# A change to a kernel

A Trainium2 kernel in raw Bass. Each change is traced through the code before it is run; then its result is given, and at the end why.

## The inputs

From the reference program:

~~~python
kernel_name = 'mk_decoder_preln_d2_seqx_r4_310a38'
~~~

The reference program's inputs, by name, type and shape:

~~~text
x: float32 [2, 1024, 256]
ctx_1024: float32 [2, 154, 256]
mask_SxS2_bk0: bool [1024, 154]
L0_attn_norm_g: float32 [256]
L0_attn_norm_b: float32 [256]
L0_attn_qw: float32 [256, 256]
L0_attn_kw: float32 [256, 256]
L0_attn_vw: float32 [256, 256]
L0_attn_ow: float32 [256, 256]
L0_attn_ob: float32 [256]
L0_attn_ffn_norm_g: float32 [256]
L0_attn_ffn_norm_b: float32 [256]
L0_attn_w1: float32 [512, 256]
L0_attn_b1: float32 [512]
L0_attn_w2: float32 [256, 512]
L0_attn_b2: float32 [256]
L0_xattn_w_q: float32 [256, 256]
L0_xattn_w_k: float32 [256, 256]
L0_xattn_w_v: float32 [256, 256]
L0_xattn_w_o: float32 [256, 256]
L0_ffn_rhs: float32 [256, 256]
L1_attn_Wq: float32 [256, 256]
L1_attn_Wk: float32 [256, 256]
L1_attn_Wv: float32 [256, 512]
L1_attn_Wg: float32 [256, 512]
L1_attn_gk_w1: float32 [256, 16]
L1_attn_gk_w2: float32 [16, 256]
L1_attn_gk_b: float32 [256]
L1_attn_Wo: float32 [512, 256]
L1_attn_rms_w: float32 [128]
L1_xattn_wq: float32 [256, 256]
L1_xattn_wk: float32 [256, 256]
L1_xattn_wv: float32 [256, 256]
L1_xattn_wo: float32 [256, 256]
L1_ffn_w1: float32 [1024, 256]
L1_ffn_conv_w: float32 [1024, 1, 3]
L1_ffn_conv_b: float32 [1024]
L1_ffn_w2: float32 [256, 1024]
~~~

## The kernel

This version passes the check below. Parts that the changes do not touch are left out, as marked.

~~~python
from contextlib import ExitStack
import math
import numpy as np
import concourse.bass as bass
from concourse import mybir
F32 = mybir.dt.float32
BF16 = mybir.dt.bfloat16
U8 = mybir.dt.uint8
ALU = mybir.AluOpType
ACT = mybir.ActivationFunctionType
AXX = mybir.AxisListType.X
P = 128
B, T, D = 2, 1024, 256
N = B * T
NT = N // P
BLK = 512
NB = N // BLK
SUB = BLK // P
KD = D // P
# ... lines 20 to 25 left out
GH, GK, GV = 4, 64, 128
LR = 16
# ... lines 28 to 34 left out
ONE = 1
# ... lines 36 to 64 left out
    c["causal"] = np.tile(p[:, None] <= p[None, :], (1, 4))
# ... lines 66 to 70 left out
        par = (at + np.arange(w)) // CTX
# ... lines 72 to 83 left out
class Space:
    pass
class Chain:
    def __init__(self, eng, sem):
        self.eng, self.sem, self.base, self.n, self.off = eng, sem, 0, 0, 0
    def begin(self, i, per):
        self.per, self.n, self.off = per, 0, i * per
    def link(self, ins):
        self.n += 1
        ins.then_inc(self.sem, 1)
        self.eng.wait_ge(self.sem, self.off + (self.base + self.n) + ONE)
    def end(self, trips=1):
        assert self.n == self.per, (self.n, self.per)
        self.base += self.per * trips
        self.n, self.off = 0, 0
# ... lines 99 to 111 left out
def tokens(i, s=0, n=1, width=D):
    return bass.ds(i * (SUB * width) + s * width, n * width)
def normalise(nc, R, dve, i, xn, last_sem):
    for s in range(SUB):
        ins = nc.vector.tensor_scalar(
            xn[:, s * D:(s + 1) * D], R.x[:, tokens(i, s)],
            R.mv[:, bass.ds(i * (2 * SUB) + 2 * s, 1)], R.rstd[:, bass.ds(i * SUB + s, 1)],
            ALU.subtract, ALU.mult)
    ins.then_inc(last_sem, 1)
def turn(nc, ps, xn, ident, last_sem, bank0=0):
    for k in range(KD):
        for s in range(SUB):
            ins = nc.tensor.transpose(ps[:, bank0 + k, s * P:(s + 1) * P],
                                      xn[:, s * D + k * P:s * D + (k + 1) * P], ident)
    ins.then_inc(last_sem, 1)
def carried(eng, sem):
    eng.sem_inc(sem, 1)
def block_stats(nc, R, chain, carrier, i):
    carried(chain.eng, carrier)
    for s in range(SUB):
        ins = nc.vector.bn_stats(R.st[:, 6 * s:6 * s + 6], R.x[:, tokens(i, s)])
    chain.link(ins)
    carried(chain.eng, carrier)
    for s in range(SUB):
        ins = nc.vector.bn_aggr(R.st_mv[:, 2 * s:2 * s + 2], R.st[:, 6 * s:6 * s + 6])
    chain.link(ins)
    chain.link(nc.vector.tensor_scalar(R.mv[:, bass.ds(i * (2 * SUB), 2 * SUB)], R.st_mv[:, :], 1.0, None, ALU.mult))
def rstd_stage(nc, R, name, loaded=False):
    R.sem.next_stage()
    with ExitStack() as ctx:
        var_ready = R.sem(f"{name}_var_ready")
        own = R.sem(f"{name}_own")
# ... lines 144 to 158 left out
def load_stage(nc, R, A):
    R.sem.next_stage()
    with ExitStack() as ctx:
        own = R.sem("load_own")
        shift_rows = ctx.enter_context(nc.sbuf_tensor("shift_rows", [16, 4 * PAIR], F32))
        carrier = R.sem("load_carrier")
# ... lines 165 to 168 left out
            nc.gpsimd.tensor_copy(R.ident_b[:, :], R.t["ident"][:, :])
# ... lines 170 to 188 left out
def affine_stage(nc, R, name, gn):
    R.sem.next_stage()
    with ExitStack() as ctx:
        def sem(n):
            return (R.sem(f"{name}_{n}"))
        def sb(n, w):
            return ctx.enter_context(nc.sbuf_tensor(f"{name}_{n}", [P, w], F32))
        own, moments_ready, groups_ready, var_ready, rstd_ready = (
            sem(n) for n in ("own", "moments_ready", "groups_ready", "var_ready", "rstd_ready"))
        cmv, gin, gm, tmp, gr = sb("cmv", 8), sb("gin", 8), sb("gm", 8), sb("tmp", 4), sb("gr", 4)
        ps = ctx.enter_context(nc.psum_tensor(f"{name}_ps", [P, 512], F32))
# ... lines 200 to 237 left out
def to_channels_stage(nc, R):
    R.sem.next_stage()
    with ExitStack() as ctx:
        def sem(n):
            return (R.sem(f"ch_{n}"))
        xn_ready, y_saved, turned, xt_saved, own, carrier = (sem(n) for n in ("xn_ready", "y_saved", "turned", "xt_saved", "own", "carrier"))
        xn = ctx.enter_context(nc.sbuf_tensor("ch_xn", [P, SUB * D], F32))
        ps = ctx.enter_context(nc.psum_tensor("ch_ps", [P, 2, 512], F32))
# ... lines 246 to 280 left out
def retention_stage(nc, R):
    R.sem.next_stage()
    with ExitStack() as ctx:
        def sem(n):
            return (R.sem(f"ret_{n}"))
        def sb(n, w):
            return ctx.enter_context(nc.sbuf_tensor(f"ret_{n}", [P, w], F32))
# ... lines 288 to 292 left out
        qt, qsq, qd = sb("qt", KD * BLK), sb("qsq", KD * BLK), sb("qd", KD * BLK)
# ... lines 294 to 298 left out
        ot, ynew, state, upd = sb("ot", D), sb("ynew", D), sb("state", D), sb("upd", D)
        ones = sb("ones", 1)
        ps = ctx.enter_context(nc.psum_tensor("ret_ps", [P, 8, 512], F32))
        KV, Y, O, U = 4, 5, 6, 7
        W = R.t
# ... lines 304 to 322 left out
                chain.link(nc.vector.tensor_scalar(state[:, :], state[:, :], W["keep"][:, bass.ds(i, 1)], None, ALU.mult))
# ... lines 324 to 460 left out
                        ins = nc.tensor.transpose(ps[:, Y, k * P:(k + 1) * P], ynew[:, k * P:(k + 1) * P], W["ident"][:, :])
# ... lines 462 to 488 left out
def ffn_stage(nc, R):
    R.sem.next_stage()
    with ExitStack() as ctx:
        def sem(n):
            return (R.sem(f"ffn_{n}"))
        def sb(n, w):
            return ctx.enter_context(nc.sbuf_tensor(f"ffn_{n}", [P, w], F32))
        xg_ready, h_ready, act_ready, out_ready, xy_added, x_done, own, carrier = (
            sem(n) for n in "xg_ready h_ready act_ready out_ready xy_added x_done own carrier".split())
        xg, hs = sb("xg", KD * BLK), sb("hs", 4 * BLK)
        ps = ctx.enter_context(nc.psum_tensor("ffn_ps", [P, 8, 512], F32))
        W = R.t
# ... lines 501 to 529 left out
                        ins = nc.tensor.matmul(ps[:, m, :], W["w1"][:, k * F1 + m * P:k * F1 + (m + 1) * P],
                                               xg[:, k * BLK:(k + 1) * BLK], start=(k == 0), stop=(k == KD - 1))
# ... lines 532 to 549 left out
        ins = nc.vector.tensor_tensor(R.x[:, tokens(i, s)], ps[:, banks[s], 0:D], R.x[:, tokens(i, s)], ALU.add)
# ... lines 551 to 558 left out
def xattn_stage(nc, R, layer):
    zero_mask = layer == 0
    L = f"xa{layer}_"
    R.sem.next_stage()
    with ExitStack() as ctx:
        def sem(n):
            return (R.sem(L + n))
        def sb(n, w, dt=F32):
            return ctx.enter_context(nc.sbuf_tensor(L + n, [P, w], dt))
# ... lines 568 to 575 left out
        xn, xt, cs = sb("xn", SUB * D), sb("xt", KD * BLK), sb("cs", KD * PAIR)
        qt, kb, vb = ([sb(f"{n}{kk}", w) for kk in range(KD)] for n, w in (("qt", BLK), ("kb", 4 * PAIR), ("vb", 3 * P)))
# ... lines 578 to 580 left out
        rd, ot = sb("rd", BLK), sb("ot", KD * BLK)
# ... lines 582 to 586 left out
        ps = ctx.enter_context(nc.psum_tensor(L + "ps", [P, 8, 512], F32))
        OD = 3
        V_B, K_B, Q_B = 5, 6, 7
        W = R.t
# ... lines 591 to 594 left out
        def schedule(eng):
            def unit(i, kk, first=False, last=False):
                for st in UNITS[kk]:
                    letter, n = st[0], int(st[1:] or 0)
                    if letter in "XQMP":
                        ii, half = i + kk, 1 - kk
                        if last:
                            continue
                    elif letter in "NO":
                        ii, half = i - 1 + kk, 1 - kk
                        if first:
                            continue
                    else:
                        ii, half = i, kk
                    yield letter, n, ii, half, ii * 2 + half
            for st in PROLOGUE:
                yield st[0], int(st[1:] or 0), 0, 0, 0
            yield from unit(0, 0, first=True)
            with eng.Fori(0, NB - 1) as i:
                yield from unit(i, 1)
                yield from unit(i + 1, 0)
            yield from unit(NB - 1, 1, last=True)
            for st in EPILOGUE:
                yield st[0], int(st[1:] or 0), NB - 1, 1, NB * 2 - 1
        @block.vector
        def _(dve):
# ... lines 621 to 630 left out
            for st, n, i, kk, u in schedule(dve):
# ... lines 632 to 672 left out
                elif st in ("T", "F") and zero_mask:
# ... lines 674 to 679 left out
                    for t in [n - 2] if st == "T" and n >= 2 else [10, 11] if st == "F" else []:
                        wd, part = MT[t // 4], slice((t % 4) * BLK, (t % 4 + 1) * BLK)
# ... lines 682 to 815 left out
        def _(act):
            for st, n, i, kk, u in schedule(act):
# ... lines 818 to 824 left out
                elif st == "M" and zero_mask:
                    act.wait_ge(sc_ready, u * 8 + n + 1 + ONE)
                    act.wait_ge(sc_made, u * 8 + max(n - 2, 0) + ONE)
                    nc.scalar.activation(sc_sb[n % 3][:, :].rearrange("p (g k) -> p g k", g=2), ps[:, 5:7, 0:PAIR], ACT.Copy).then_inc(sc_copied, 1)
                elif st == "P":
                    act.wait_ge(mt_ready, u + 1 + ONE)
                    nc.scalar.activation(mt[0:16, :], ps[0:16, Q_B, 0:256].bitcast(BF16), ACT.Copy).then_inc(mt_saved, 1)
                elif st == "T" and n > 0 or st == "F":
                    t = n - 1 if st == "T" else 11
                    wd, part = MT[t // 4], slice((t % 4) * BLK, (t % 4 + 1) * BLK)
# ... lines 835 to 841 left out
                    nc.scalar.activation(to[0:wd, part], ps[0:wd, t % 3, :], ACT.Exp).then_inc(e_ready, 1)
def int8_stage(nc, R):
    R.sem.next_stage()
    with ExitStack() as ctx:
        def sem(n):
            return (R.sem(f"i8_{n}"))
        def sb(n, w, dt=F32):
            return ctx.enter_context(nc.sbuf_tensor(f"i8_{n}", [P, w], dt))
        (rs_ready, rs_row_ready, wq_ready, xq_ready, turned, xt_saved, out_ready, x_done, own, carrier) = (
            sem(n) for n in "rs_ready rs_row_ready wq_ready xq_ready turned xt_saved out_ready x_done own carrier".split())
        wmax, wrow, wf, wq = sb("wmax", KD), sb("wrow", D), sb("wf", KD * D), sb("wq", KD * D, BF16)
        winv = sb("winv", D)
        xn, am, ri, ls = sb("xn", SUB * D), sb("am", SUB), sb("ri", SUB), sb("ls", SUB)
        xq, xt, sc = sb("xq", SUB * D, BF16), sb("xt", KD * BLK, BF16), sb("sc", SUB * D)
        ps = ctx.enter_context(nc.psum_tensor("i8_ps", [P, 8, 512], F32))
        W = R.t
# ... lines 858 to 860 left out
        def _(dve):
# ... lines 862 to 866 left out
            dve.sem_inc(rs_ready, 1)
# ... lines 868 to 875 left out
            dve.sem_inc(wq_ready, 1)
            chain.link(nc.vector.memset(am[:, :], 0.0))
            chain.end()
            with dve.Fori(0, NB) as i:
# ... lines 880 to 889 left out
                dve.wait_ge(turned, i + ONE)
                for s in range(SUB):
                    chain.link(nc.vector.tensor_scalar(xn[:, s * D:(s + 1) * D], xn[:, s * D:(s + 1) * D], ri[:, s:s + 1], MAGIC, ALU.mult, ALU.add))
                nc.vector.tensor_scalar(xq[:, :], xn[:, :], -MAGIC, None, ALU.add).then_inc(xq_ready, 1)
# ... lines 894 to 896 left out
                for s in range(SUB):
                    ins = nc.vector.tensor_tensor(R.x[:, tokens(i, s)], sc[:, s * D:(s + 1) * D], R.x[:, tokens(i, s)], ALU.add)
                chain.link(ins)
                block_stats(nc, R, chain, carrier, i)
                dve.sem_inc(x_done, 1)
                chain.end(NB)
        @block.tensor
        def _(pe):
            pe.wait_ge(rs_ready, 1 + ONE)
            for k in range(KD):
                ins = nc.tensor.matmul(ps[:, 2, k * P:(k + 1) * P], wmax[:, k:k + 1].to_broadcast([P, P]), W["ident"][:, :], start=True, stop=True)
            ins.then_inc(rs_row_ready, 1)
            pe.wait_ge(wq_ready, 1 + ONE)
            with pe.Fori(0, NB) as i:
                pe.wait_ge(xq_ready, i + 1 + ONE)
                pe.wait_ge(xt_saved, i + ONE)
                for k in range(KD):
                    for s in range(SUB):
                        ins = nc.tensor.transpose(xtp[k][:, s * P:(s + 1) * P], xq[:, s * D + k * P:s * D + (k + 1) * P], R.ident_b[:, :])
                ins.then_inc(turned, 1)
                pe.wait_ge(xt_saved, i + 1 + ONE)
                pe.wait_ge(x_done, i + ONE)
                for s in range(SUB):
                    for k in range(KD):
                        ins = nc.tensor.matmul(ps[:, 4 + s, 0:D], xt[:, k * BLK + s * P:k * BLK + (s + 1) * P], wq[:, k * D:(k + 1) * D],
                                               start=(k == 0), stop=(k == KD - 1))
                ins.then_inc(out_ready, 1)
        @block.scalar
        def _(act):
            with act.Fori(0, NB) as i:
                act.wait_ge(turned, i + 1 + ONE)
                act.wait_ge(out_ready, i + ONE)
# ... lines 929 to 934 stand in the diff
        def sem(n):
# ... lines 936 to 1159 stand in the diff
        def sem(n):
            return (R.sem(f"bn_{n}"))
        def sb(n, w, dt=F32):
            return ctx.enter_context(nc.sbuf_tensor(f"bn_{n}", [P, w], dt))
        S = Space()
        (S.sums_ready, S.mean_ready, S.w_ready, S.xn_ready, S.xq_ready, S.turned, S.xt_saved, S.sr_ready, S.own,
         S.h_mm, S.hs_ready, S.t0_ready, S.conv_ready, S.e_ready, S.f_ready, S.tr_mm, S.r_ready, S.r_saved, S.q_ready,
         S.qt_mm, S.qt_saved, S.out_mm, S.x_done, S.pool_own) = (
            sem(n) for n in (
                "sums_ready mean_ready w_ready xn_ready xq_ready turned xt_saved sr_ready own h_mm hs_ready t0_ready "
                "conv_ready e_ready f_ready tr_mm r_ready r_saved q_ready qt_mm qt_saved out_mm x_done pool_own").split())
        w1q, w2q = sb("w1q", KD * FH, BF16), sb("w2q", NC * D, BF16)
        HX = N + 2
        xq_t, srow = sb("xq_t", KD * HX, BF16), sb("srow", HX)
        ps = ctx.enter_context(nc.psum_tensor("bn_ps", [P, 8, 512], F32))
        W = R.t
        ws, wm, winv = sb("ws", 2), sb("wm", 2), sb("winv", 2)
        with ExitStack() as ctx1:
            def sb1(n, w, dt=F32):
                return ctx1.enter_context(nc.sbuf_tensor(f"bn_{n}", [P, w], dt))
            wf = sb1("wf", KD * FH)
            xn, xq, am, sc, ri = sb1("xn", SUB * D), sb1("xq", SUB * D, BF16), sb1("am", SUB), sb1("sc", SUB), sb1("ri", SUB)
            with nc.Block() as block:
                @block.vector
                def _(dve):
                    chain = Chain(dve, S.own)
                    chain.begin(0, 13)
                    for n in range(2):
                        chain.link(nc.vector.tensor_reduce(ws[:, n:n + 1], W[f"bw{n + 1}"][:, :], AXX, ALU.add, apply_absolute_value=True))
                    dve.sem_inc(S.sums_ready, 1)
# ... lines 1190 to 1194 left out
                    for n, wq in enumerate((w1q, w2q)):
# ... lines 1196 to 1201 left out
                    with dve.Fori(0, NB) as i:
# ... lines 1203 to 1211 left out
                        dve.wait_ge(S.turned, i + ONE)
# ... lines 1213 to 1217 left out
                        nc.vector.tensor_scalar(xq[:, :], xn[:, :], -MAGIC, None, ALU.add).then_inc(S.xq_ready, 1)
                        chain.end(NB)
                @block.tensor
                def _(pe):
                    pe.wait_ge(S.sums_ready, 1 + ONE)
                    nc.tensor.matmul(ps[:, 7, 0:2], W["ones"][:, :], ws[:, :], start=True, stop=True).then_inc(S.mean_ready, 1)
                    with pe.Fori(0, NB) as i:
                        pe.wait_ge(S.xq_ready, i + 1 + ONE)
                        pe.wait_ge(S.xt_saved, i + ONE)
# ... lines 1227 to 1230 left out
                        ins.then_inc(S.turned, 1)
                        for s in range(SUB):
                            ins = nc.tensor.matmul(ps[:, 2, s * P:(s + 1) * P], sc[:, s:s + 1].to_broadcast([P, P]), W["ident"][:, :], start=True, stop=True)
                        ins.then_inc(S.sr_ready, 1)
                @block.scalar
                def _(act):
                    with act.Fori(0, NB) as i:
                        act.wait_ge(S.own, 3 + ONE)
                        act.wait_ge(S.turned, i + 1 + ONE)
# ... lines 1240 to 1242 left out
                        nc.scalar.activation(srow[:, bass.ds(i * BLK + 1, BLK)], ps[:, 2, :], ACT.Copy).then_inc(S.xt_saved, 1)
        hs, t0, ex = sb("hs", BLK + 2), [sb("t0", BLK), sb("t1", BLK)], sb("ex", BLK)
# ... lines 1245 to 1305 left out
                            ins = nc.tensor.transpose(ps[:, 2 + c // 4, (c % 4) * P:(c % 4 + 1) * P], f[:, c * BLK + s * P:c * BLK + (s + 1) * P], W["ident"][:, :])
# ... lines 1307 to 1339 left out
def program(nc, A, out, stages=99, only=None):
    R = Space()
    with ExitStack() as ctx:
        def sb(n, w, dt=F32):
            return ctx.enter_context(nc.sbuf_tensor(n, [P, w], dt))
        R.x, R.mv, R.rv, R.rstd = sb("x_res", NT * D), sb("mv", 2 * NT), sb("rv", NT), sb("rstd", NT)
        R.st, R.st_mv = sb("st", 6 * SUB), sb("st_mv", 2 * SUB)
        R.order = [n for n in A if n not in ("x", "shift_rows")]
        R.t = {n: sb(f"w_{n}", A[n].shape[1], A[n].dtype) for n in R.order}
        R.eps = R.t["eps"]
        R.ident_b, R.shift_rows = sb("ident_b", P, BF16), sb("shift_rows_b", 4 * PAIR, BF16)
        R.sem = Semaphores(nc)
        R.s_x, R.s_c, R.s_w = (ctx.enter_context(nc.semaphore(n)) for n in ("x_loaded", "first_loaded", "weights_loaded"))
        R.all_w = 16 * (len(R.order) - len(FIRST) + 1)
# ... lines 1354 to 1356 left out
        if wanted(0):
            with ExitStack() as ctx2:
                def sb2(n, w, dt=F32):
                    return ctx2.enter_context(nc.sbuf_tensor(n, [P, w], dt))
# ... lines 1361 to 1382 left out
def layout(inp):
# ... lines 1384 to 1408 left out
    a["gk_b"], a["rms_w"] = bcast(n["L1_attn_gk_b"]), bcast(np.tile(n["L1_attn_rms_w"], GH))
# ... lines 1410 to 1425 left out
~~~

## The check

Each version is built for the chip and then run in the instruction-level simulator with its race detector on. The run must end, and the outputs must be finite and agree with the reference within bounds. A version can fail by a data race, a semaphore race, a deadlock, NaN or inf, wrong values, a read of memory that it has not written, or a refusal by the build. The simulator fills memory that was never written with NaN and refuses most reads of bytes that still belong to an earlier tile.

## Change 1, to the kernel above

~~~diff
--- before.py
+++ after.py
@@ -929,6 +929,10 @@
                 for k in range(KD):
                     ins = nc.scalar.activation(xt[:, k * BLK:(k + 1) * BLK], xtp[k], ACT.Copy)
                 ins.then_inc(xt_saved, 1)
+GLA_HEAD = "X 1 Q L K N Ga Gb P0".split()
+GLA_CHUNKS = "P1 M0 P2 M1 P3 M2 M3".split()
+GLA_TURN = "X 1 Q L K N t0 Ga w0 t1 Gb w1 P0 t2 w2 t3 w3 S".split()
+GLA_TAIL = "N t0 w0 t1 w1 t2 w2 t3 w3 S".split()
 def gla_stage(nc, R):
     R.sem.next_stage()
     with ExitStack() as ctx:
@@ -936,224 +940,297 @@
             return (R.sem(f"gla_{n}"))
         def sb(n, w, dt=F32):
             return ctx.enter_context(nc.sbuf_tensor(f"gla_{n}", [P, w], dt))
-        S = Space()
-        (S.xn_ready, S.turned, S.xt_saved, S.q_ready, S.q_saved, S.k_ready, S.k_saved, S.g1_ready, S.g1_saved,
-         S.gl_ready, S.z_ready, S.zneg_ready, S.e_ready, S.l_ready, S.g_ready, S.G_ready, S.c_ready, S.eq_ready,
-         S.suf_ready, S.es_ready, S.q1_ready, S.v_mm, S.v_saved, S.kt_mm, S.kd_ready, S.gate_mm, S.gate_e,
-         S.gate_ready, S.a_mm, S.a_ready, S.st_ready, S.o_mm, S.sq_ready, S.rr_ready, S.o_ready, S.ot_mm, S.ot_saved,
-         S.su_mm, S.out_mm, S.x_done, S.own, S.act_own, S.carrier) = (
-            sem(n) for n in (
-                "xn_ready turned xt_saved q_ready q_saved k_ready k_saved g1_ready g1_saved gl_ready z_ready zneg_ready "
-                "e_ready l_ready g_ready G_ready c_ready eq_ready suf_ready es_ready q1_ready v_mm v_saved kt_mm kd_ready "
-                "gate_mm gate_e gate_ready a_mm a_ready st_ready o_mm sq_ready rr_ready o_ready ot_mm ot_saved su_mm "
-                "out_mm x_done own act_own carrier").split())
+        (xn_ready, turned, xt_saved, q_mm, q_saved, k_mm, k_saved, g1_mm, g1_saved, gl_mm, z_ready, zneg_ready,
+         e_ready, l_ready, g_ready, ga_mm, gb_mm, gate_e, gate_ready, sums_mm, c_ready, eq_ready, q1_ready, kt_mm,
+         es_ready, kd_ready, v_mm, v_saved, scores_mm, a_ready, sst_ready, su_mm, state_done, o_mm, og_ready, sq_ready,
+         log_ready, rr_ready, on_ready, ot_mm, ot_saved, out_mm, x_done, own, carrier) = (
+            sem(n) for n in "xn_ready turned xt_saved q_mm q_saved k_mm k_saved g1_mm g1_saved gl_mm z_ready zneg_ready "
+            "e_ready l_ready g_ready ga_mm gb_mm gate_e gate_ready sums_mm c_ready eq_ready q1_ready kt_mm "
+            "es_ready kd_ready v_mm v_saved scores_mm a_ready sst_ready su_mm state_done o_mm og_ready sq_ready "
+            "log_ready rr_ready on_ready ot_mm ot_saved out_mm x_done own carrier".split())
         xn, xt, qt, kt = sb("xn", SUB * D), sb("xt", KD * BLK), sb("qt", KD * BLK), sb("kt", KD * BLK)
-        g1 = sb("g1", BLK)
-        z, zn, eg, lg, g = sb("z", SUB * D), sb("zn", SUB * D), sb("eg", SUB * D), sb("lg", SUB * D), sb("g", SUB * D)
-        ce, nce = sb("ce", KD), sb("nce", KD)
-        ec, eend = sb("ec", KD), sb("eend", KD)
-        eq, ek, es = sb("eq", D), sb("ek", D), sb("es", D)
-        q1, k1, kd = sb("q1", 2 * D), sb("k1", D), sb("kd", D)
-        v, ge, gate, a = sb("v", 512), sb("ge", SUB * 512), sb("gate", SUB * 512), sb("a", 512)
-        state, sst = sb("state", D), sb("sst", D)
-        osq, ss, rr, o, ot = sb("osq", 512), sb("ss", GH), sb("rr", GH), sb("o", 512), sb("ot", 512)
+        g1, z, zn, g = sb("g1", BLK), sb("z", SUB * D), sb("zn", SUB * D), sb("g", SUB * D)
+        ce, nce, eq, ek, es = sb("ce", KD), sb("nce", KD), sb("eq", D), sb("ek", D), sb("es", D)
+        two = lambda n, w: [sb(f"{n}{c}", w) for c in range(2)]
+        ec, eend, q1, k1, kd, v = two("ec", KD), two("eend", KD), two("q1", 2 * D), two("k1", D), two("kd", D), two("v", 512)
+        gate, a, state, sst = sb("gate", SUB * 512), sb("a", 512), sb("state", D), sb("sst", D)
+        osq, ss, rr, og, ot = sb("osq", 512), sb("ss", SUB * GH), sb("rr", SUB * GH), sb("og", SUB * 512), sb("ot", 512)
         ps = ctx.enter_context(nc.psum_tensor("gla_ps", [P, 8, 512], F32))
         W = R.t
         block = ctx.enter_context(nc.Block())
+        def schedule(eng):
+            for st in GLA_HEAD:
+                yield (st if st[0] == "G" else st[0]), 0, 0, 0
+            with eng.Fori(0, NB - 1) as i:
+                for order in (GLA_CHUNKS, GLA_TURN):
+                    for st in order:
+                        s = int(st[1]) if st[0] in "PMtw" else 0
+                        ii = i + 1 if st[0] in "X1QLKNG" or st == "P0" else i
+                        yield (st if st[0] == "G" else st[0]), s, ii, ii * SUB + s
+            i = NB - 1
+            for order in (GLA_CHUNKS, GLA_TAIL):
+                for st in order:
+                    s = int(st[1]) if st[0] in "PMtw" else 0
+                    yield (st if st[0] == "G" else st[0]), s, i + (st == "N"), i * SUB + s
+        head_of = lambda i: not isinstance(i, int) or i < NB
+        tail_of = lambda i: not isinstance(i, int) or i > 0
+        less = lambda c: max(c - 1, 0) if isinstance(c, int) else c - 1
+        half = lambda t: t[:, :].rearrange("p (k n) -> p k n", k=KD)
         @block.vector
         def _(dve):
-            chain = Chain(dve, S.own)
-            chain.begin(0, 2)
-            chain.link(nc.vector.memset(state[:, :], 0.0))
-            chain.link(nc.vector.memset(q1[:, :], 0.0))
-            chain.end()
-            with dve.Fori(0, NB) as i:
-                chain.begin(i, 2 + SUB * 2 + 3)
-                dve.wait_ge(S.turned, i + ONE)
-                normalise(nc, R, dve, i, xn, S.xn_ready)
-                chain.link(nc.vector.tensor_scalar(state[:, :], state[:, :], W["keep"][:, bass.ds(i, 1)], None, ALU.mult))
-                dve.wait_ge(S.gl_ready, i + 1 + ONE)
-                chain.link(nc.vector.tensor_tensor(z[:, :].rearrange("p (s d) -> p s d", d=D), ps[:, 4:6, :].rearrange("p b (s d) -> p (b s) d", d=D),
-                                                   W["gk_b"][:, :].unsqueeze(1).to_broadcast([P, SUB, D]), ALU.add))
-                nc.vector.scalar_tensor_tensor(zn[:, :], z[:, :], -1.0, z[:, :], ALU.mult, ALU.min).then_inc(S.zneg_ready, 1)
-                dve.wait_ge(S.l_ready, i + 1 + ONE)
-                nc.vector.scalar_tensor_tensor(g[:, :], z[:, :], 0.0, lg[:, :], ALU.min, ALU.subtract).then_inc(S.g_ready, 1)
-                for s in range(SUB):
-                    c = i * SUB + s
-                    dve.wait_ge(S.G_ready, c + 1 + ONE)
-                    Gt = ps[:, 0, 0:D].rearrange("p (k n) -> p k n", k=KD)
-                    dve.wait_ge(S.eq_ready, c + ONE)
-                    nc.vector.tensor_copy(ce[:, :], Gt[:, :, 63])
-                    nc.vector.tensor_scalar(nce[:, :], Gt[:, :, 63], -1.0, None, ALU.mult).then_inc(S.c_ready, 1)
-                    dve.wait_ge(S.eq_ready, c + 1 + ONE)
-                    dve.wait_ge(S.a_mm, c + ONE)
-                    dve.wait_ge(S.o_mm, c + ONE)
-                    tok = lambda t: t[:, :].rearrange("p (k n) -> p k n", k=KD)[:, :, s * P:(s + 1) * P]
-                    half = lambda t: t[:, :].rearrange("p (k n) -> p k n", k=KD)
+            nc.vector.memset(state[:, :], 0.0)
+            nc.vector.memset(q1[0][:, :], 0.0)
+            nc.vector.memset(q1[1][:, :], 0.0).then_inc(own, 1)
+            dve.wait_ge(own, 1 + ONE)
+            stats = Chain(dve, own)
+            stats.base = 1
+            for st, s, i, c in schedule(dve):
+                b = s % 2
+                if st == "X":
+                    dve.wait_ge(turned, i + ONE)
+                    normalise(nc, R, dve, i, xn, xn_ready)
+                elif st == "L":
+                    dve.wait_ge(gl_mm, i + 1 + ONE)
+                    dve.wait_ge(g_ready, i + ONE)
+                    dve.wait_ge(l_ready, i + ONE)
+                    nc.vector.tensor_tensor(z[:, :].rearrange("p (s d) -> p s d", d=D), ps[:, 0:2, :].rearrange("p b (s d) -> p (b s) d", d=D),
+                                            W["gk_b"][:, :].unsqueeze(1).to_broadcast([P, SUB, D]), ALU.add).then_inc(z_ready, 1)
+                    dve.wait_ge(z_ready, i + 1 + ONE)
+                    nc.vector.scalar_tensor_tensor(zn[:, :], z[:, :], -1.0, z[:, :], ALU.mult, ALU.min).then_inc(zneg_ready, 1)
+                elif st == "N" and head_of(i):
+                    dve.wait_ge(l_ready, i + 1 + ONE)
+                    dve.wait_ge(kt_mm, i * SUB + ONE)
+                    nc.vector.scalar_tensor_tensor(g[:, :], z[:, :], 0.0, zn[:, :], ALU.min, ALU.subtract).then_inc(g_ready, 1)
+                elif st == "P":
+                    dve.wait_ge(sums_mm, c + 1 + ONE)
+                    dve.wait_ge(eq_ready, c + ONE)
+                    nc.vector.tensor_copy(ce[:, :], ps[:, 0, 0:D].rearrange("p (k n) -> p k n", k=KD)[:, :, 63])
+                    nc.vector.tensor_scalar(nce[:, :], ps[:, 0, 0:D].rearrange("p (k n) -> p k n", k=KD)[:, :, 63], -1.0, None,
+                                            ALU.mult).then_inc(c_ready, 1)
+                    dve.wait_ge(eq_ready, c + 1 + ONE)
+                    dve.wait_ge(o_mm, less(c) + ONE)
+                    tok = lambda t: half(t)[:, :, s * P:(s + 1) * P]
                     for par in range(2):
                         r = slice(64 * par, 64 * par + 64)
-                        nc.vector.scalar_tensor_tensor(q1[r, :].rearrange("p (k a n) -> p k a n", k=KD, a=2)[:, :, par, :], tok(qt)[r], 0.125,
+                        nc.vector.scalar_tensor_tensor(q1[b][r, :].rearrange("p (k a n) -> p k a n", k=KD, a=2)[:, :, par, :], tok(qt)[r], 0.125,
                                                        half(eq)[r], ALU.mult, ALU.mult)
-                    nc.vector.tensor_tensor(half(k1), tok(kt), half(ek), ALU.mult).then_inc(S.q1_ready, 1)
-                    for k in range(KD):
-                        ins = nc.vector.tensor_scalar(sst[:, k * P:(k + 1) * P], state[:, k * P:(k + 1) * P], ec[:, k:k + 1], None, ALU.mult)
-                    ins.then_inc(S.st_ready, 1)
-                    dve.wait_ge(S.kt_mm, c + 1 + ONE)
-                    dve.wait_ge(S.es_ready, c + 1 + ONE)
-                    dve.wait_ge(S.su_mm, c + ONE)
-                    nc.vector.tensor_tensor(kd[:, :], ps[:, 1, 0:D], es[:, :], ALU.mult).then_inc(S.kd_ready, 1)
-                    dve.wait_ge(S.a_mm, c + 1 + ONE)
-                    nc.vector.scalar_tensor_tensor(a[:, :], ps[:, 4, :], 3e38, W["causal"][:, :], ALU.min, ALU.mult).then_inc(S.a_ready, 1)
-                    dve.wait_ge(S.rr_ready, c + 1 + ONE)
+                    nc.vector.tensor_tensor(half(k1[b]), tok(kt), half(ek), ALU.mult).then_inc(q1_ready, 1)
+                    dve.wait_ge(es_ready, c + 1 + ONE)
+                    nc.vector.tensor_tensor(kd[b][:, :], ps[:, 1, 0:D], es[:, :], ALU.mult).then_inc(kd_ready, 1)
+                elif st == "M":
+                    dve.wait_ge(state_done, c + i + ONE)
                     if s == 0:
-                        dve.wait_ge(S.gate_ready, i + 1 + ONE)
-                    dve.wait_ge(S.ot_mm, c + ONE)
+                        nc.vector.tensor_scalar(state[:, :], state[:, :], W["keep"][:, bass.ds(i, 1)], None, ALU.mult).then_inc(state_done, 1)
+                        dve.wait_ge(state_done, c + i + 1 + ONE)
+                    else:
+                        dve.wait_ge(state_done, c + i + 1 + ONE)
+                    dve.wait_ge(o_mm, c + ONE)
+                    for k in range(KD):
+                        ins = nc.vector.tensor_scalar(sst[:, k * P:(k + 1) * P], state[:, k * P:(k + 1) * P], ec[b][:, k:k + 1], None, ALU.mult)
+                    ins.then_inc(sst_ready, 1)
+                    dve.wait_ge(scores_mm, c + 1 + ONE)
+                    nc.vector.scalar_tensor_tensor(a[:, :], ps[:, 4, :], 3e38, W["causal"][:, :], ALU.min, ALU.mult).then_inc(a_ready, 1)
+                    dve.wait_ge(su_mm, c + 1 + ONE)
+                    dve.wait_ge(sst_ready, c + 1 + ONE)
+                    for k in range(KD):
+                        ins = nc.vector.scalar_tensor_tensor(state[:, k * P:(k + 1) * P], state[:, k * P:(k + 1) * P], eend[b][:, k:k + 1],
+                                                             ps[:, 6, k * P:(k + 1) * P], ALU.mult, ALU.add)
+                    ins.then_inc(state_done, 1)
+                    dve.wait_ge(o_mm, c + 1 + ONE)
+                    if s == 0:
+                        dve.wait_ge(gate_ready, i + 1 + ONE)
+                        dve.wait_ge(ot_mm, i * SUB + ONE)
+                    nc.vector.tensor_tensor(og[:, s * 512:(s + 1) * 512], ps[:, 5, :], gate[:, s * 512:(s + 1) * 512], ALU.mult).then_inc(og_ready, 1)
+                elif st == "t":
+                    if s == 0:
+                        dve.wait_ge(rr_ready, i + 1 + ONE)
+                        dve.wait_ge(og_ready, c + SUB + ONE)
                     for h in range(GH):
-                        ins = nc.vector.scalar_tensor_tensor(o[:, h * GV:(h + 1) * GV], ps[:, 5, h * GV:(h + 1) * GV], rr[:, h:h + 1],
-                                                             gate[:, s * 512 + h * GV:s * 512 + (h + 1) * GV], ALU.mult, ALU.mult)
-                    ins.then_inc(S.o_ready, 1)
-                    dve.wait_ge(S.su_mm, c + 1 + ONE)
-                    for k in range(KD):
-                        ins = nc.vector.scalar_tensor_tensor(state[:, k * P:(k + 1) * P], state[:, k * P:(k + 1) * P], eend[:, k:k + 1],
-                                                             ps[:, 6, k * P:(k + 1) * P], ALU.mult, ALU.add)
-                    chain.link(ins)
-                    dve.wait_ge(S.out_mm, c + 1 + ONE)
-                    chain.link(nc.vector.tensor_tensor(R.x[:, tokens(i, s)], ps[:, 7, 0:D], R.x[:, tokens(i, s)], ALU.add))
-                    dve.sem_inc(S.x_done, 1)
-                block_stats(nc, R, chain, S.carrier, i)
-                chain.end(NB)
+                        part = og[:, s * 512 + h * GV:s * 512 + (h + 1) * GV]
+                        ins = nc.vector.tensor_scalar(part, part, rr[:, s * GH + h:s * GH + h + 1], None, ALU.mult)
+                    ins.then_inc(on_ready, 1)
+                elif st == "w":
+                    dve.wait_ge(out_mm, c + 1 + ONE)
+                    nc.vector.tensor_tensor(R.x[:, tokens(i, s)], ps[:, 3, 0:D], R.x[:, tokens(i, s)], ALU.add).then_inc(x_done, 1)
+                elif st == "S":
+                    dve.wait_ge(x_done, i * SUB + SUB + ONE)
+                    stats.begin(i, 3)
+                    block_stats(nc, R, stats, carrier, i)
         @block.gpsimd
         def _(pool):
             with pool.Fori(0, NB) as i:
-                pool.wait_ge(S.gate_e, i + 1 + ONE)
-                pool.wait_ge(S.o_ready, i * SUB + ONE)
-                nc.gpsimd.tensor_tensor(gate[:, :].rearrange("p (s n) -> p s n", s=SUB), ge[:, :].rearrange("p (s n) -> p s n", s=SUB),
-                                        W["rms_w"][:, :].unsqueeze(1).to_broadcast([P, SUB, 512]), ALU.mult).then_inc(S.gate_ready, 1)
+                pool.wait_ge(gate_e, i * 2 + 2 + ONE)
+                nc.gpsimd.tensor_tensor(gate[:, :].rearrange("p (s n) -> p s n", s=SUB), gate[:, :].rearrange("p (s n) -> p s n", s=SUB),
+                                        W["rms_w"][:, :].unsqueeze(1).to_broadcast([P, SUB, 512]), ALU.mult).then_inc(gate_ready, 1)
         @block.tensor
         def _(pe):
-            with pe.Fori(0, NB) as i:
-                pe.wait_ge(S.xn_ready, i + 1 + ONE)
-                pe.wait_ge(S.x_done, i * SUB + ONE)
-                turn(nc, ps, xn, W["ident"][:, :], S.turned)
-                pe.wait_ge(S.xt_saved, i + 1 + ONE)
-                for s in range(SUB):
-                    for k in range(KD):
-                        ins = nc.tensor.matmul(ps[:, s, :], xt[:, k * BLK + s * P:k * BLK + (s + 1) * P], W["gWg"][:, k * 512:(k + 1) * 512],
+            def project(bank, w, xs, signal):
+                for m in range(KD):
+                    for k in range(KD):
+                        ins = nc.tensor.matmul(ps[:, bank[m], :], W[w][:, k * D + m * P:k * D + (m + 1) * P],
+                                               xt[:, k * BLK:(k + 1) * BLK], start=(k == 0), stop=(k == KD - 1))
+                ins.then_inc(signal, 1)
+            for st, s, i, c in schedule(pe):
+                b = s % 2
+                xs = [xt[:, k * BLK + s * P:k * BLK + (s + 1) * P] for k in range(KD)]
+                if st == "X":
+                    pe.wait_ge(xn_ready, i + 1 + ONE)
+                    pe.wait_ge(kd_ready, i * SUB + ONE)
+                    turn(nc, ps, xn, W["ident"][:, :], turned)
+                elif st == "1":
+                    pe.wait_ge(xt_saved, i + 1 + ONE)
+                    pe.wait_ge(v_saved, i * SUB + ONE)
+                    for k in range(KD):
+                        ins = nc.tensor.matmul(ps[0:LR, 2, :], W["gk_w1"][:, k * LR:(k + 1) * LR], xt[:, k * BLK:(k + 1) * BLK],
                                                start=(k == 0), stop=(k == KD - 1))
-                ins.then_inc(S.gate_mm, 1)
-                pe.wait_ge(S.gate_e, i + 1 + ONE)
-                for n, (w, r) in enumerate((("gWq", S.q_ready), ("gWk", S.k_ready))):
-                    for m in range(KD):
+                    ins.then_inc(g1_mm, 1)
+                elif st == "Q":
+                    pe.wait_ge(og_ready, i * SUB + ONE)
+                    pe.wait_ge(sq_ready, i * SUB + ONE)
+                    project((4, 5), "gWq", xs, q_mm)
+                elif st == "L":
+                    pe.wait_ge(g1_saved, i + 1 + ONE)
+                    for t in range(SUB):
+                        ins = nc.tensor.matmul(ps[:, t // 2, (t % 2) * D:(t % 2 + 1) * D], g1[0:LR, t * P:(t + 1) * P], W["gk_w2"][0:LR, :],
+                                               start=True, stop=True)
+                    ins.then_inc(gl_mm, 1)
+                elif st == "K":
+                    pe.wait_ge(state_done, i * (SUB + 1) + ONE)
+                    project((2, 6), "gWk", xs, k_mm)
+                elif st in ("Ga", "Gb"):
+                    if st == "Ga":
+                        pe.wait_ge(q_saved, i + 1 + ONE)
+                    else:
+                        pe.wait_ge(z_ready, i + 1 + ONE)
+                    for t in range(2):
+                        bank, tile = (4 + t, t) if st == "Ga" else (t, 2 + t)
                         for k in range(KD):
-                            ins = nc.tensor.matmul(ps[:, 2 * n + m, :], W[w][:, k * D + m * P:k * D + (m + 1) * P],
-                                                   xt[:, k * BLK:(k + 1) * BLK], start=(k == 0), stop=(k == KD - 1))
-                    ins.then_inc(r, 1)
-                for k in range(KD):
-                    ins = nc.tensor.matmul(ps[0:LR, 6, :], W["gk_w1"][:, k * LR:(k + 1) * LR], xt[:, k * BLK:(k + 1) * BLK],
-                                           start=(k == 0), stop=(k == KD - 1))
-                ins.then_inc(S.g1_ready, 1)
-                pe.wait_ge(S.g1_saved, i + 1 + ONE)
-                for s in range(SUB):
-                    ins = nc.tensor.matmul(ps[:, 4 + s // 2, (s % 2) * D:(s % 2 + 1) * D], g1[0:LR, s * P:(s + 1) * P], W["gk_w2"][0:LR, :],
-                                           start=True, stop=True)
-                ins.then_inc(S.gl_ready, 1)
-                pe.wait_ge(S.g_ready, i + 1 + ONE)
-                pe.wait_ge(S.k_saved, i + 1 + ONE)
-                for s in range(SUB):
-                    c = i * SUB + s
-                    xs = [xt[:, k * BLK + s * P:k * BLK + (s + 1) * P] for k in range(KD)]
-                    pe.wait_ge(S.q1_ready, c + ONE)
-                    pe.wait_ge(S.es_ready, c + ONE)
+                            ins = nc.tensor.matmul(ps[:, bank, :], xt[:, k * BLK + tile * P:k * BLK + (tile + 1) * P], W["gWg"][:, k * 512:(k + 1) * 512],
+                                                   start=(k == 0), stop=(k == KD - 1))
+                    ins.then_inc(ga_mm if st == "Ga" else gb_mm, 1)
+                elif st == "P":
+                    if s == 0:
+                        pe.wait_ge(g_ready, i + 1 + ONE)
+                        pe.wait_ge(gate_e, i * 2 + 2 + ONE)
+                        pe.wait_ge(k_saved, i + 1 + ONE)
+                    pe.wait_ge(q1_ready, c + ONE)
                     for k in range(KD):
                         ins = nc.tensor.matmul(ps[:, 0, k * P:(k + 1) * P], g[:, s * D + k * P:s * D + (k + 1) * P], W["prefix"][:, :], start=True, stop=True)
-                    ins.then_inc(S.G_ready, 1)
-                    pe.wait_ge(S.kd_ready, c + ONE)
+                    ins.then_inc(sums_mm, 1)
+                    pe.wait_ge(kd_ready, c + ONE)
+                    nc.tensor.matmul(ps[:, 1, D:2 * D], W["suffix"][:, :], g[:, s * D:(s + 1) * D], start=True, stop=True)
                     for k in range(KD):
                         ins = nc.tensor.matmul(ps[:, 1, 0:D], xs[k], W["gWk"][:, k * D:(k + 1) * D], start=(k == 0), stop=(k == KD - 1))
-                    ins.then_inc(S.kt_mm, 1)
-                    pe.wait_ge(S.x_done, c + ONE)
-                    nc.tensor.matmul(ps[:, 7, 0:D], W["suffix"][:, :], g[:, s * D:(s + 1) * D], start=True, stop=True).then_inc(S.suf_ready, 1)
-                    pe.wait_ge(S.v_saved, c + ONE)
+                    ins.then_inc(kt_mm, 1)
+                    pe.wait_ge(v_saved, c + ONE)
                     for k in range(KD):
                         ins = nc.tensor.matmul(ps[:, 2, :], xs[k], W["gWv"][:, k * 512:(k + 1) * 512], start=(k == 0), stop=(k == KD - 1))
-                    ins.then_inc(S.v_mm, 1)
-                    pe.wait_ge(S.q1_ready, c + 1 + ONE)
-                    pe.wait_ge(S.a_ready, c + ONE)
-                    for k in range(KD):
-                        ins = nc.tensor.matmul(ps[:, 4, k * 2 * P:(k + 1) * 2 * P], k1[:, k * P:(k + 1) * P], q1[:, k * 2 * P:(k + 1) * 2 * P],
+                    ins.then_inc(v_mm, 1)
+                elif st == "M":
+                    pe.wait_ge(q1_ready, c + 1 + ONE)
+                    pe.wait_ge(a_ready, c + ONE)
+                    for k in range(KD):
+                        ins = nc.tensor.matmul(ps[:, 4, k * 2 * P:(k + 1) * 2 * P], k1[b][:, k * P:(k + 1) * P], q1[b][:, k * 2 * P:(k + 1) * 2 * P],
                                                start=True, stop=True)
-                    ins.then_inc(S.a_mm, 1)
-                    pe.wait_ge(S.v_saved, c + 1 + ONE)
-                    pe.wait_ge(S.kd_ready, c + 1 + ONE)
+                    ins.then_inc(scores_mm, 1)
+                    pe.wait_ge(v_saved, c + 1 + ONE)
+                    pe.wait_ge(kd_ready, c + 1 + ONE)
+                    pe.wait_ge(state_done, c + i + (1 if s > 0 else 0) + ONE)
                     for h in range(GH):
                         ins = nc.tensor.matmul(ps[64 * (h % 2):64 * (h % 2) + 64, 6, (h // 2) * P:(h // 2 + 1) * P],
-                                               kd[:, h * GK:(h + 1) * GK], v[:, h * GV:(h + 1) * GV], start=True, stop=True, skip_group_check=True)
-                    ins.then_inc(S.su_mm, 1)
-                    pe.wait_ge(S.st_ready, c + 1 + ONE)
-                    pe.wait_ge(S.a_ready, c + 1 + ONE)
-                    pe.wait_ge(S.o_ready, c + ONE)
+                                               kd[b][:, h * GK:(h + 1) * GK], v[b][:, h * GV:(h + 1) * GV], start=True, stop=True, skip_group_check=True)
+                    ins.then_inc(su_mm, 1)
+                    pe.wait_ge(sst_ready, c + 1 + ONE)
+                    pe.wait_ge(a_ready, c + 1 + ONE)
+                    pe.wait_ge(og_ready, c + ONE)
+                    pe.wait_ge(sq_ready, c + ONE)
                     for h in range(GH):
-                        nc.tensor.matmul(ps[:, 5, h * P:(h + 1) * P], q1[:, h * P:(h + 1) * P], sst[:, (h // 2) * P:(h // 2 + 1) * P],
+                        nc.tensor.matmul(ps[:, 5, h * P:(h + 1) * P], q1[b][:, h * P:(h + 1) * P], sst[:, (h // 2) * P:(h // 2 + 1) * P],
                                          start=True, stop=False)
-                        ins = nc.tensor.matmul(ps[:, 5, h * P:(h + 1) * P], a[:, h * P:(h + 1) * P], v[:, h * GV:(h + 1) * GV], start=False, stop=True)
-                    ins.then_inc(S.o_mm, 1)
-                    pe.wait_ge(S.o_ready, c + 1 + ONE)
+                        ins = nc.tensor.matmul(ps[:, 5, h * P:(h + 1) * P], a[:, h * P:(h + 1) * P], v[b][:, h * GV:(h + 1) * GV], start=False, stop=True)
+                    ins.then_inc(o_mm, 1)
+                elif st == "t":
+                    pe.wait_ge(on_ready, c + 1 + ONE)
+                    pe.wait_ge(ot_saved, c + ONE)
                     for h in range(GH):
-                        ins = nc.tensor.transpose(ps[:, 4, h * P:(h + 1) * P], o[:, h * P:(h + 1) * P], W["ident"][:, :])
-                    ins.then_inc(S.ot_mm, 1)
-                    pe.wait_ge(S.ot_saved, c + 1 + ONE)
-                    pe.wait_ge(S.es_ready, c + 1 + ONE)
+                        ins = nc.tensor.transpose(ps[:, 7, h * P:(h + 1) * P], og[:, s * 512 + h * P:s * 512 + (h + 1) * P], W["ident"][:, :])
+                    ins.then_inc(ot_mm, 1)
+                elif st == "w":
+                    pe.wait_ge(ot_saved, c + 1 + ONE)
+                    pe.wait_ge(x_done, c + ONE)
                     for h in range(GH):
-                        ins = nc.tensor.matmul(ps[:, 7, 0:D], ot[:, h * P:(h + 1) * P], W["gWo"][:, h * D:(h + 1) * D], start=(h == 0), stop=(h == GH - 1))
-                    ins.then_inc(S.out_mm, 1)
+                        ins = nc.tensor.matmul(ps[:, 3, 0:D], ot[:, h * P:(h + 1) * P], W["gWo"][:, h * D:(h + 1) * D], start=(h == 0), stop=(h == GH - 1))
+                    ins.then_inc(out_mm, 1)
         @block.scalar
         def _(act):
-            with act.Fori(0, NB) as i:
-                act.wait_ge(S.turned, i + 1 + ONE)
-                nc.scalar.activation(xt[:, :].rearrange("p (k n) -> p k n", k=KD), ps[:, 0:2, :], ACT.Copy).then_inc(S.xt_saved, 1)
-                act.wait_ge(S.gate_mm, i + 1 + ONE)
-                act.wait_ge(S.gate_ready, i + ONE)
-                nc.scalar.activation(ge[:, :].rearrange("p (s n) -> p s n", s=SUB), ps[:, 0:4, :], ACT.Silu).then_inc(S.gate_e, 1)
-                act.wait_ge(S.q1_ready, i * SUB + ONE)
-                act.wait_ge(S.g1_ready, i + 1 + ONE)
-                nc.scalar.activation(g1[0:LR, :], ps[0:LR, 6, :], ACT.Copy).then_inc(S.g1_saved, 1)
-                nc.scalar.activation(qt[:, :].rearrange("p (k n) -> p k n", k=KD), ps[:, 0:2, :], ACT.Copy)
-                nc.scalar.activation(kt[:, :].rearrange("p (k n) -> p k n", k=KD), ps[:, 2:4, :], ACT.Copy).then_inc(S.k_saved, 1)
-                act.wait_ge(S.zneg_ready, i + 1 + ONE)
-                nc.scalar.activation(eg[:, :], zn[:, :], ACT.Exp).then_inc(S.e_ready, 1)
-                act.wait_ge(S.e_ready, i + 1 + ONE)
-                nc.scalar.activation(lg[:, :], eg[:, :], ACT.Ln, bias=1.0).then_inc(S.l_ready, 1)
-                for s in range(SUB):
-                    c = i * SUB + s
-                    act.wait_ge(S.c_ready, c + 1 + ONE)
-                    act.wait_ge(S.q1_ready, c + ONE)
-                    act.wait_ge(S.st_ready, c + ONE)
-                    act.wait_ge(S.x_done, c + ONE)
+            for st, s, i, c in schedule(act):
+                b = s % 2
+                if st == "X":
+                    act.wait_ge(turned, i + 1 + ONE)
+                    act.wait_ge(v_mm, i * SUB + ONE)
+                    nc.scalar.activation(xt[:, :].rearrange("p (k n) -> p k n", k=KD), ps[:, 0:2, :], ACT.Copy).then_inc(xt_saved, 1)
+                elif st == "1":
+                    act.wait_ge(g1_mm, i + 1 + ONE)
+                    act.wait_ge(gl_mm, i + ONE)
+                    nc.scalar.activation(g1[0:LR, :], ps[0:LR, 2, :], ACT.Copy).then_inc(g1_saved, 1)
+                elif st == "Q":
+                    act.wait_ge(q_mm, i + 1 + ONE)
+                    act.wait_ge(q1_ready, i * SUB + ONE)
+                    nc.scalar.activation(qt[:, :].rearrange("p (k n) -> p k n", k=KD), ps[:, 4:6, :], ACT.Copy).then_inc(q_saved, 1)
+                elif st == "L":
+                    act.wait_ge(zneg_ready, i + 1 + ONE)
+                    nc.scalar.activation(zn[:, :], zn[:, :], ACT.Exp).then_inc(e_ready, 1)
+                elif st == "K":
+                    act.wait_ge(k_mm, i + 1 + ONE)
+                    nc.scalar.activation(kt[:, 0:BLK], ps[:, 2, :], ACT.Copy)
+                    nc.scalar.activation(kt[:, BLK:2 * BLK], ps[:, 6, :], ACT.Copy).then_inc(k_saved, 1)
+                elif st == "N":
+                    if head_of(i):
+                        act.wait_ge(e_ready, i + 1 + ONE)
+                        nc.scalar.activation(zn[:, :], zn[:, :], ACT.Ln, bias=1.0).then_inc(l_ready, 1)
+                    if tail_of(i):
+                        act.wait_ge(sq_ready, i * SUB + ONE)
+                        act.wait_ge(on_ready, i * SUB - SUB + ONE)
+                        nc.scalar.activation(rr[:, :], ss[:, :], ACT.Ln, scale=1.0 / GV, bias=R.eps[:, 0:1]).then_inc(log_ready, 1)
+                        act.wait_ge(log_ready, i + ONE)
+                        nc.scalar.activation(rr[:, :], rr[:, :], ACT.Exp, scale=-0.5).then_inc(rr_ready, 1)
+                elif st == "Ga":
+                    act.wait_ge(ga_mm, i + 1 + ONE)
+                    act.wait_ge(og_ready, i * SUB + ONE)
+                    nc.scalar.activation(gate[:, 0:1024].rearrange("p (s n) -> p s n", s=2), ps[:, 4:6, :], ACT.Silu).then_inc(gate_e, 1)
+                elif st == "Gb":
+                    act.wait_ge(gb_mm, i + 1 + ONE)
+                    nc.scalar.activation(gate[:, 1024:2048].rearrange("p (s n) -> p s n", s=2), ps[:, 0:2, :], ACT.Silu).then_inc(gate_e, 1)
+                elif st == "P":
+                    act.wait_ge(c_ready, c + 1 + ONE)
+                    act.wait_ge(q1_ready, c + ONE)
+                    act.wait_ge(og_ready, less(c) + ONE)
                     for k in range(KD):
                         f = slice(k * P, (k + 1) * P)
                         nc.scalar.activation(eq[:, f], ps[:, 0, f], ACT.Exp, bias=nce[:, k:k + 1])
                         nc.scalar.activation(ek[:, f], ps[:, 0, f], ACT.Exp, bias=ce[:, k:k + 1], scale=-1.0)
                     Gt = ps[:, 0, 0:D].rearrange("p (k n) -> p k n", k=KD)
-                    nc.scalar.activation(ec[:, :], Gt[:, :, 63], ACT.Exp)
-                    nc.scalar.activation(eend[:, :], Gt[:, :, 127], ACT.Exp).then_inc(S.eq_ready, 1)
-                    act.wait_ge(S.suf_ready, c + 1 + ONE)
-                    act.wait_ge(S.kd_ready, c + ONE)
-                    nc.scalar.activation(es[:, :], ps[:, 7, 0:D], ACT.Exp).then_inc(S.es_ready, 1)
-                    act.wait_ge(S.v_mm, c + 1 + ONE)
-                    act.wait_ge(S.su_mm, c + ONE)
-                    act.wait_ge(S.o_mm, c + ONE)
-                    nc.scalar.activation(v[:, :], ps[:, 2, :], ACT.Copy).then_inc(S.v_saved, 1)
-                    act.wait_ge(S.o_mm, c + 1 + ONE)
+                    nc.scalar.activation(ec[b][:, :], Gt[:, :, 63], ACT.Exp)
+                    nc.scalar.activation(eend[b][:, :], Gt[:, :, 127], ACT.Exp).then_inc(eq_ready, 1)
+                    act.wait_ge(kt_mm, c + 1 + ONE)
+                    act.wait_ge(kd_ready, c + ONE)
+                    nc.scalar.activation(es[:, :], ps[:, 1, D:2 * D], ACT.Exp).then_inc(es_ready, 1)
+                    act.wait_ge(v_mm, c + 1 + ONE)
+                    act.wait_ge(o_mm, less(c) + ONE)
+                    nc.scalar.activation(v[b][:, :], ps[:, 2, :], ACT.Copy).then_inc(v_saved, 1)
+                elif st == "M":
+                    act.wait_ge(o_mm, c + 1 + ONE)
+                    act.wait_ge(sq_ready, c + ONE)
+                    if s == 0:
+                        act.wait_ge(log_ready, i + ONE)
                     for h in range(GH):
-                        ins = nc.scalar.activation(osq[:, h * GV:(h + 1) * GV], ps[:, 5, h * GV:(h + 1) * GV], ACT.Square, accum_out=ss[:, h:h + 1])
-                    ins.then_inc(S.sq_ready, 1)
-                    act.wait_ge(S.sq_ready, c + 1 + ONE)
-                    nc.scalar.activation(ss[:, :], ss[:, :], ACT.Ln, scale=1.0 / GV, bias=R.eps[:, 0:1]).then_inc(S.act_own, 1)
-                    act.wait_ge(S.act_own, c + 1 + ONE)
-                    nc.scalar.activation(rr[:, :], ss[:, :], ACT.Exp, scale=-0.5).then_inc(S.rr_ready, 1)
-                    act.wait_ge(S.ot_mm, c + 1 + ONE)
-                    act.wait_ge(S.out_mm, c + ONE)
-                    nc.scalar.activation(ot[:, :], ps[:, 4, :], ACT.Copy).then_inc(S.ot_saved, 1)
+                        ins = nc.scalar.activation(osq[:, h * GV:(h + 1) * GV], ps[:, 5, h * GV:(h + 1) * GV], ACT.Square,
+                                                   accum_out=ss[:, s * GH + h:s * GH + h + 1])
+                    ins.then_inc(sq_ready, 1)
+                elif st == "t":
+                    act.wait_ge(ot_mm, c + 1 + ONE)
+                    act.wait_ge(out_mm, c + ONE)
+                    nc.scalar.activation(ot[:, :], ps[:, 7, :], ACT.Copy).then_inc(ot_saved, 1)
 def bitnet_stage(nc, R):
     R.sem.next_stage()
     with ExitStack() as ctx:
~~~

### Trace

1. The diff, in order.
- Four schedule strings are new. `gla_stage` gets 45 plainly named semaphores in place of 43.
- `eg`, `lg`, `ge` and `o` go. `zn` and `gate` are worked in place, and `og` holds four chunks.
- `ec, eend, q1, k1, kd, v` become pairs indexed by `b = s % 2`. `ss` and `rr` grow to 16 columns.
- `schedule(eng)` runs head, `Fori(0, NB - 1)` and tail on vector, tensor and scalar. Pool keeps `Fori(0, NB)`.
- PSUM: X, L, Gb and sums use banks 0 and 1 (bank 1 also suffix and kt); g1, v and half of K use 2; out uses 3; Q, Ga, scores and o use 4 and 5; half of K and su use 6; ot uses 7.

2. Names and space. The tuple and its string agree in order, 45 each. Floats per partition: old 4096+512+5120+8+768+1024+512+4096+512+512+512+8+1024 = 18704; new 4096+512+3072+4+768+8+3072+3072+3104 = 17708. The stage shrinks. Whether two more semaphores fit depends on the left-out `Semaphores`; 45 against 256 in the hardware gives no reason to expect a refusal.

3. Schedule, NB = 4.
- Head: block 0 through P0, all ints.
- Trip 0: P1 M0 P2 M1 P3 M2 M3 with `ii`=0, then X..N, Ga, Gb, P0 with `ii`=1, t/w/S with `ii`=0.
- Trip 2 prepares block 3. The tail runs block 3's chunks, then N with i=4: `head_of(4)` is False, so no `g` and no first Ln; `tail_of` is True.
- Head N has i=0, so no rr work.

Every engine sees each block once, and Pool's four trips match eight `gate_e` increments.

4. `state_done`. Block i adds one for keep and four for the chunks. At M0 the wait is `c + i` = 5i, then 5i+1 after keep. At s=3 it is 5i+4, which is 1+3. PE's su waits 5i at s=0 and 5i+s+1 later, so DVE's earlier state updates have read bank 6. K waits `i * (SUB + 1)` = 5i before writing bank 6. All agree.

5. Double buffers. P at c overwrites `q1[b], k1[b], kd[b]` of c-2 after `o_mm >= less(c) + ONE`, that is c-1 completed, chunks 0..c-2. PE's scores and su precede o, and the Trainium skill says matmuls complete in program order. ACT's `v[b]` has the same wait. `ec[b], eend[b]` wait for `og_ready` c-1; DVE reads both before og at c-2. At c=0 `less` gives 0; at P0 of block 1 it gives 3. The zero halves of both `q1` come from the memsets, waited through `own`. Closed.

6. Banks 0 and 1.
- X waits `kd_ready` 4i, after eq and kd of the last chunk.
- L follows `xt_saved`; Gb follows `z_ready` i+1; P0 follows `gate_e` 2i+2.
- The next P waits `q1_ready` c before bank 0 and `kd_ready` c before bank 1.
- Suffix at 256:512 and kt at 0:256 share bank 1. The second `start` clears bits only, and suffix is already a complete group. ACT reads after `kt_mm`, DVE after `es_ready`.

In order.

7. Banks 2 to 7.
- Bank 2: g1 waits `v_saved` 4i; K follows L's `g1_saved`; v at P0 follows `k_saved`.
- Bank 4: Q waits `og_ready` 4i, and `a` precedes og on DVE; Ga waits `q_saved`; scores follow P0's `gate_e`.
- Bank 5: o waits `og_ready` c and `sq_ready` c.
- Bank 3 waits `x_done` c; bank 7 waits `ot_saved` c.

Every PE write follows the last reader.

8. Bank 5 readers. Could DVE's `og` and ACT's `Square` meet? Both wait `o_mm` c+1 and read `ps[:, 5, ...]`. Previously DVE came after `rr_ready`; now nothing orders the two. For the chip, the Trainium skill's PSUM page counts two engines reading one bank and quadrant as a collision. The bytes are only read by both, so there is no read/write hazard. Whether the race detector counts read against read is not shown by any printed line. This stays open as a risk.

9. In-place buffers.
- `zn`: DVE writes, Exp after `zneg_ready`, Ln after `e_ready`, `g` after `l_ready`; the next write waits `g_ready` i and `l_ready` i. The formula min(z,0)-ln(1+exp(-|z|)) is kept.
- `gate`: Silu twice, Pool after 2i+2, DVE after `gate_ready` i+1; the next Ga waits `og_ready` 4i.
- `g`: N waits `kt_mm` 4i, after every prefix and suffix matmul of the block before.
- `og`: M0 waits `ot_mm` 4i; t0 waits `og_ready` 4i+4 and `rr_ready` i+1.

Closed.

10. `ss` and `rr`. Block 0's squares fill columns 0..15. N with ii=1 waits `sq_ready` 4, `on_ready` 0, then Ln, `log_ready` 1, Exp, `rr_ready` 1. In block 1, M0 waits `log_ready` 1 before rewriting `ss`. N with ii=2 waits `on_ready` 4 before rewriting `rr`. t uses `rr[:, s*GH+h]`, the column written for that chunk. Gating before scaling leaves the product unchanged.

11. ACT inputs. `xt` for block 1 waits `v_mm` 4, the last reader of `xt`. `g1` waits `gl_mm` i; `qt` waits `q1_ready` 4i, and `kt` follows on the same engine. DVE's reads of `qt` and `kt` come after `eq_ready`, issued later on strict-FIFO ACT. `ot` waits `out_mm` c.

12. Is there a cycle? In M0, PE does scores and su, then waits `sst_ready` and `a_ready`. DVE issues both before waiting `su_mm` and `o_mm`. ACT waits `o_mm`. In TURN, ACT's N supplies `rr_ready` before t0; PE t0 needs only `on_ready`; ACT's Ga and Gb come before P0, which needs `gate_e`. P0 on DVE needs sums and eq, both ahead of t2 on their engines. Pool needs only `gate_e`. No cycle.

13. Statistics. `own` is 1 after the memsets. `stats.base = 1` and `begin(i, 3)` give thresholds 3i+1+n+ONE: 3, 4, 5 at block 0 and 6, 7, 8 at block 1, matching three links. Inside the block only DVE increments `own`. S waits `x_done` 4i+4. X for block i+1 reads other rows of `R.x` and `R.mv` than w and S write.

14. Weighing. Counts, slots, lifetimes and order close. The one open place is the unordered DVE/ACT read pair on bank 5, possible rather than certain, and a fault only if reads count as a conflict. The riskiest written reuse is the parity buffers, closed by `dve.wait_ge(o_mm, less(c) + ONE)`. The forecast is a pass, with B as the main alternative.

Verdict before the run: it passes the check (chance of passing: 75 in 100).

### Result

The version failed with a data race.

~~~text
PsumBankConflict: PSUM bank conflict (core 0): DVE READ(gla_ps) and the earlier Activation READ(gla_ps) both use PSUM bank 5, partitions 0-31, and nothing orders them: the earlier instruction is Activation instruction #352 and engine DVE is only synchronized with Activation instructions through #350.
Prior Instruction I-5319 : ACT Activation wait:S[gla_log_ready]>=R[Activation_tmp_5316] out=[dt.float32@gla_osq_set:[[512, 128], [1, 128]], dt.float32@gla_ss_set:[[16, 128], [1, 1]]] in=[dt.float32@gla_ps_set+2560:[[4096, 128], [1, 128]], 0, 1, 0] func=ActivationFunctionType.Square 
Current Instruction I-4339 : DVE TensorTensor wait:S[gla_ot_mm]>=R[DVE_tmp_4306] out=[dt.float32@gla_og_set:[[2048, 128], [1, 512]]] in=[dt.float32@gla_ps_set+2560:[[4096, 128], [1, 512]], dt.float32@gla_gate_set:[[2048, 128], [1, 512]]] op=AluOpType.mult  update:S[gla_og_ready]++1
~~~

## Trying a fix

Step 8 found it: DVE's `og` product (I-4339) and ACT's `Square` (I-5319) both read bank 5 after `o_mm`. DVE is synchronized only through ACT #350, not #352. Waiting for this chunk's `sq_ready` supplies the order that the dropped `rr_ready` wait gave.

~~~diff
--- before.py
+++ after.py
@@ -1041,4 +1041,5 @@
                         dve.wait_ge(gate_ready, i + 1 + ONE)
                         dve.wait_ge(ot_mm, i * SUB + ONE)
+                    dve.wait_ge(sq_ready, c + 1 + ONE)
                     nc.vector.tensor_tensor(og[:, s * 512:(s + 1) * 512], ps[:, 5, :], gate[:, s * 512:(s + 1) * 512], ALU.mult).then_inc(og_ready, 1)
                 elif st == "t":
~~~

`sq_ready` rises once per chunk, after the fourth `Square`, so `c + 1 + ONE` orders all of ACT's bank 5 reads before DVE's. ACT's M at c needs only `o_mm` c+1 and its own earlier `sq_ready` and `log_ready`; none depends on `og` of c, so no cycle arises. No semaphore or space is added. The other banks already pass between readers through semaphores. A later fault hidden by this early stop is the main remaining risk. Chance of passing: 86 in 100.

The patched version passed the check.

The run confirms that one wait for `sq_ready` clears the conflict and that no second fault lay behind it in the simulator; the patched version was not run on a chip. The patch cures the fault. It gives up the overlap of `og` with the same chunk's `Square` reads, which is the conflict itself. The `o_mm` wait left above it is now implied. No other printed place needs the same mend.

## Why change 1 failed

The deciding rule is on the Trainium skill's PSUM page: two engines on one bank and 32-partition quadrant at once collide, reads against reads included. The checker enforces it.

A run on a chip would go wrong if the reads overlap: that page measured ScalarE-read with VectorE-read raising `PSUM_COLLISION` on every execute, with mostly wrong data.

Before the change, VectorE read the chunk's output only after `dve.wait_ge(S.rr_ready, c + 1 + ONE)`, downstream of the Squares.

The trace in hindsight. Step 8 found the exact pair and the collision rule, then went wrong by leaving the case open because "Whether the race detector counts read against read is not shown by any printed line". No line of the check settles that in words, but the check names a data race as a way to fail, and the PSUM page counts reads against reads. That was enough to forecast a data race.

Step 7's "Every PE write follows the last reader" holds for bank 5, but it covers only writers against readers. Step 14 then called the pair "possible rather than certain" as if that softened it; a missing order is itself what the checker reports.

Step 9 accepted `og` for its buffer hazards, which hold, without returning to its PSUM operand.

To carry over. When a change moves a PSUM read to another place, list every access to that bank and quadrant and find an order, by one semaphore or a chain of them, between each pair of accesses on different engines, two reads included; a shared wait on the producing matmul orders neither against the other.
